# Layer 1 scan loop: the B-weighted input kept in PSUM, with the eight-bank split and its waits redrawn

A Trainium2 kernel in raw Bass, reviewed for correctness before it was run.

## The reference

~~~python
import numpy as np
import jax
import jax.numpy as jnp
def _softmax(x, axis=-1):
    return jax.nn.softmax(x, axis=axis)
def _gelu(x):
    return jax.nn.gelu(x, approximate=True)
def _silu(x):
    return jax.nn.silu(x)
def _sigmoid(x):
    return jax.nn.sigmoid(x)
def _layernorm(x, axis=-1, eps=1e-5):
    m = jnp.mean(x, axis=axis, keepdims=True)
    v = jnp.var(x, axis=axis, keepdims=True)
    return (x - m) / jnp.sqrt(v + eps)
def _scatter_add(tgt, idx, src, axis=0):
    return tgt.at[idx].add(src)
def _segment_sum(src, seg, n):
    return jax.ops.segment_sum(src, seg, n)
kernel_name = 'mk_conv_seq_d2_conv_nchw128_bf2295'
def setup_inputs(seed: int = 0):
    np.random.seed(seed)
    _w = jnp.asarray
    def _rec_inputs():
        import jax
        import jax.numpy as jnp
        _gk = jax.random.key(seed)
        x = -0.0005207 + 1.001 * jax.random.normal(jax.random.fold_in(_gk, 1), (4, 128, 64, 64), jnp.float32)
        return x
    x = _rec_inputs()
    def _L0_conv_setup():
        import jax, jax.numpy as jnp
        import numpy as np
        EPS = 1e-05
        key = jax.random.key(seed)
        ks = jax.random.split(key, 10)
        B, C, H, W = (4, 128, 64, 64)
        s = 1.0 / np.sqrt(C)
        return {'x': jax.random.normal(ks[0], (B, C, H, W), dtype=jnp.float32), 'Wq': jax.random.normal(ks[1], (C, C), dtype=jnp.float32) * s, 'bq': jax.random.normal(ks[2], (C,), dtype=jnp.float32) * 0.01, 'Wk': jax.random.normal(ks[3], (C, C), dtype=jnp.float32) * s, 'bk': jax.random.normal(ks[4], (C,), dtype=jnp.float32) * 0.01, 'Wv': jax.random.normal(ks[5], (C, C), dtype=jnp.float32) * s, 'bv': jax.random.normal(ks[6], (C,), dtype=jnp.float32) * 0.01, 'Wo': jax.random.normal(ks[7], (C, C), dtype=jnp.float32) * s, 'bo': jax.random.normal(ks[8], (C,), dtype=jnp.float32) * 0.01, 'gamma': jnp.ones((C,), dtype=jnp.float32), 'beta': jnp.zeros((C,), dtype=jnp.float32)}
    _L0_conv_all = _L0_conv_setup()
    _L0_conv_in = {k: v for k, v in _L0_conv_all.items() if k in ('Wq', 'bq', 'Wk', 'bk', 'Wv', 'bv', 'Wo', 'bo', 'gamma', 'beta', )}
    del _L0_conv_all
    def _L1_conv_setup():
        import jax, jax.numpy as jnp
        import numpy as np
        C = 128
        D_STATE = 16
        D_CONV = 4
        EXPAND = 2
        D_INNER = EXPAND * C
        DT_RANK = (C + 15) // 16
        B_SZ, H, W = (4, 64, 64)
        def _selective_scan(x, dt, A, B, Cm, D):
            b, l, d = x.shape
            def step(h, inp):
                xt, dtt, Bt, Ct = inp
                dA = jnp.exp(dtt[..., None] * A)
                h = dA * h + dtt[..., None] * Bt[:, None, :] * xt[..., None]
                y = jnp.einsum('bdn,bn->bd', h, Ct)
                return (h, y)
            h0 = jnp.zeros((b, d, A.shape[1]), x.dtype)
            xs = (x.transpose(1, 0, 2), dt.transpose(1, 0, 2), B.transpose(1, 0, 2), Cm.transpose(1, 0, 2))
            _, ys = jax.lax.scan(step, h0, xs)
            return ys.transpose(1, 0, 2) + x * D
        def _mamba(u, in_proj_w, conv1d_w, conv1d_b, x_proj_w, dt_proj_w, dt_proj_b, A_log, D, out_proj_w):
            xz = jnp.einsum('bld,ed->ble', u, in_proj_w)
            xi, z = jnp.split(xz, 2, axis=-1)
            xc = jax.lax.conv_general_dilated(xi.transpose(0, 2, 1), conv1d_w, (1,), ((D_CONV - 1, 0),), dimension_numbers=('NCH', 'OIH', 'NCH'), feature_group_count=D_INNER)
            xs = jax.nn.silu((xc + conv1d_b[None, :, None]).transpose(0, 2, 1))
            x_dbl = jnp.einsum('bld,rd->blr', xs, x_proj_w)
            dt = jax.nn.softplus(jnp.einsum('blr,dr->bld', x_dbl[..., :DT_RANK], dt_proj_w) + dt_proj_b)
            Bm = x_dbl[..., DT_RANK:DT_RANK + D_STATE]
            Cm = x_dbl[..., DT_RANK + D_STATE:]
            A = -jnp.exp(A_log)
            y = _selective_scan(xs, dt, A, Bm, Cm, D)
            y = y * jax.nn.silu(z)
            return jnp.einsum('bld,od->blo', y, out_proj_w)
        key = jax.random.key(seed)
        ks = jax.random.split(key, 12)
        n = lambda k, s, sc=0.02: jax.random.normal(k, s, dtype=jnp.float32) * sc
        return {'x': jax.random.normal(ks[0], (B_SZ, C, H, W), dtype=jnp.float32), 'conv_spatial_w': n(ks[1], (C, C, 3, 3)), 'conv_spatial_b': jnp.zeros((C,), jnp.float32), 'conv_spectral_w': n(ks[2], (2 * C, 2 * C, 1, 1)), 'conv_spectral_b': jnp.zeros((2 * C,), jnp.float32), 'in_proj_w': n(ks[3], (2 * D_INNER, C)), 'conv1d_w': n(ks[4], (D_INNER, 1, D_CONV), 0.2), 'conv1d_b': jnp.zeros((D_INNER,), jnp.float32), 'x_proj_w': n(ks[5], (DT_RANK + 2 * D_STATE, D_INNER)), 'dt_proj_w': n(ks[6], (D_INNER, DT_RANK), 0.1), 'dt_proj_b': n(ks[7], (D_INNER,), 0.1), 'A_log': jnp.log(jnp.broadcast_to(jnp.arange(1, D_STATE + 1, dtype=jnp.float32), (D_INNER, D_STATE))), 'D': jnp.ones((D_INNER,), jnp.float32), 'out_proj_w': n(ks[8], (C, D_INNER))}
    _L1_conv_all = _L1_conv_setup()
    _L1_conv_in = {k: v for k, v in _L1_conv_all.items() if k in ('conv_spatial_w', 'conv_spatial_b', 'conv_spectral_w', 'conv_spectral_b', 'in_proj_w', 'conv1d_w', 'conv1d_b', 'x_proj_w', 'dt_proj_w', 'dt_proj_b', 'A_log', 'D', 'out_proj_w', )}
    del _L1_conv_all
    return {
        "x": x,
        "L0_conv_Wq": _L0_conv_in["Wq"],
        "L0_conv_bq": _L0_conv_in["bq"],
        "L0_conv_Wk": _L0_conv_in["Wk"],
        "L0_conv_bk": _L0_conv_in["bk"],
        "L0_conv_Wv": _L0_conv_in["Wv"],
        "L0_conv_bv": _L0_conv_in["bv"],
        "L0_conv_Wo": _L0_conv_in["Wo"],
        "L0_conv_bo": _L0_conv_in["bo"],
        "L0_conv_gamma": _L0_conv_in["gamma"],
        "L0_conv_beta": _L0_conv_in["beta"],
        "L1_conv_conv_spatial_w": _L1_conv_in["conv_spatial_w"],
        "L1_conv_conv_spatial_b": _L1_conv_in["conv_spatial_b"],
        "L1_conv_conv_spectral_w": _L1_conv_in["conv_spectral_w"],
        "L1_conv_conv_spectral_b": _L1_conv_in["conv_spectral_b"],
        "L1_conv_in_proj_w": _L1_conv_in["in_proj_w"],
        "L1_conv_conv1d_w": _L1_conv_in["conv1d_w"],
        "L1_conv_conv1d_b": _L1_conv_in["conv1d_b"],
        "L1_conv_x_proj_w": _L1_conv_in["x_proj_w"],
        "L1_conv_dt_proj_w": _L1_conv_in["dt_proj_w"],
        "L1_conv_dt_proj_b": _L1_conv_in["dt_proj_b"],
        "L1_conv_A_log": _L1_conv_in["A_log"],
        "L1_conv_D": _L1_conv_in["D"],
        "L1_conv_out_proj_w": _L1_conv_in["out_proj_w"],
    }
def reference(x, L0_conv_Wq, L0_conv_bq, L0_conv_Wk, L0_conv_bk, L0_conv_Wv, L0_conv_bv, L0_conv_Wo, L0_conv_bo, L0_conv_gamma, L0_conv_beta, L1_conv_conv_spatial_w, L1_conv_conv_spatial_b, L1_conv_conv_spectral_w, L1_conv_conv_spectral_b, L1_conv_in_proj_w, L1_conv_conv1d_w, L1_conv_conv1d_b, L1_conv_x_proj_w, L1_conv_dt_proj_w, L1_conv_dt_proj_b, L1_conv_A_log, L1_conv_D, L1_conv_out_proj_w):
    import jax
    import jax.numpy as jnp
    def _L0_conv_ref(x, Wq, bq, Wk, bk, Wv, bv, Wo, bo, gamma, beta):
        import jax, jax.numpy as jnp
        import numpy as np
        EPS = 1e-05
        B, C, H, W = x.shape
        num_heads = 4
        head_dim = C // num_heads
        scale = head_dim ** (-0.5)
        x_flat = x.reshape(B, C, H * W).transpose(0, 2, 1)
        def split_heads(t):
            return t.reshape(B, H * W, num_heads, head_dim).transpose(0, 2, 1, 3)
        Q = split_heads(x_flat @ Wq + bq)
        K = split_heads(x_flat @ Wk + bk)
        V = split_heads(x_flat @ Wv + bv)
        attn = jax.nn.softmax(jnp.einsum('bhnd,bhmd->bhnm', Q, K) * scale, axis=-1)
        out = jnp.einsum('bhnm,bhmd->bhnd', attn, V)
        out = out.transpose(0, 2, 1, 3).reshape(B, H * W, C)
        out = out @ Wo + bo
        y = out + x_flat
        mu = jnp.mean(y, axis=-1, keepdims=True)
        var = jnp.mean(jnp.square(y - mu), axis=-1, keepdims=True)
        y = (y - mu) / jnp.sqrt(var + EPS) * gamma + beta
        return y.transpose(0, 2, 1).reshape(B, C, H, W)
    def _L1_conv_ref(x, conv_spatial_w, conv_spatial_b, conv_spectral_w, conv_spectral_b, in_proj_w, conv1d_w, conv1d_b, x_proj_w, dt_proj_w, dt_proj_b, A_log, D, out_proj_w):
        import jax, jax.numpy as jnp
        import numpy as np
        C = 128
        D_STATE = 16
        D_CONV = 4
        EXPAND = 2
        D_INNER = EXPAND * C
        DT_RANK = (C + 15) // 16
        B_SZ, H, W = (4, 64, 64)
        def _selective_scan(x, dt, A, B, Cm, D):
            b, l, d = x.shape
            def step(h, inp):
                xt, dtt, Bt, Ct = inp
                dA = jnp.exp(dtt[..., None] * A)
                h = dA * h + dtt[..., None] * Bt[:, None, :] * xt[..., None]
                y = jnp.einsum('bdn,bn->bd', h, Ct)
                return (h, y)
            h0 = jnp.zeros((b, d, A.shape[1]), x.dtype)
            xs = (x.transpose(1, 0, 2), dt.transpose(1, 0, 2), B.transpose(1, 0, 2), Cm.transpose(1, 0, 2))
            _, ys = jax.lax.scan(step, h0, xs)
            return ys.transpose(1, 0, 2) + x * D
        def _mamba(u, in_proj_w, conv1d_w, conv1d_b, x_proj_w, dt_proj_w, dt_proj_b, A_log, D, out_proj_w):
            xz = jnp.einsum('bld,ed->ble', u, in_proj_w)
            xi, z = jnp.split(xz, 2, axis=-1)
            xc = jax.lax.conv_general_dilated(xi.transpose(0, 2, 1), conv1d_w, (1,), ((D_CONV - 1, 0),), dimension_numbers=('NCH', 'OIH', 'NCH'), feature_group_count=D_INNER)
            xs = jax.nn.silu((xc + conv1d_b[None, :, None]).transpose(0, 2, 1))
            x_dbl = jnp.einsum('bld,rd->blr', xs, x_proj_w)
            dt = jax.nn.softplus(jnp.einsum('blr,dr->bld', x_dbl[..., :DT_RANK], dt_proj_w) + dt_proj_b)
            Bm = x_dbl[..., DT_RANK:DT_RANK + D_STATE]
            Cm = x_dbl[..., DT_RANK + D_STATE:]
            A = -jnp.exp(A_log)
            y = _selective_scan(xs, dt, A, Bm, Cm, D)
            y = y * jax.nn.silu(z)
            return jnp.einsum('bld,od->blo', y, out_proj_w)
        b, c, h, w = x.shape
        spatial = jax.lax.conv_general_dilated(x, conv_spatial_w, (1, 1), ((1, 1), (1, 1)), dimension_numbers=('NCHW', 'OIHW', 'NCHW')) + conv_spatial_b[None, :, None, None]
        u = x.transpose(0, 2, 3, 1).reshape(b, h * w, c)
        ym = _mamba(u, in_proj_w, conv1d_w, conv1d_b, x_proj_w, dt_proj_w, dt_proj_b, A_log, D, out_proj_w)
        ym = ym.reshape(b, h, w, c).transpose(0, 3, 1, 2)
        fft = jnp.fft.rfft2(x, axes=(-2, -1))
        cat = jnp.concatenate([fft.real, fft.imag], axis=1)
        fc = jnp.einsum('bchw,oc->bohw', cat, conv_spectral_w[:, :, 0, 0]) + conv_spectral_b[None, :, None, None]
        fr, fi = jnp.split(fc, 2, axis=1)
        spectral = jnp.fft.irfft2(jax.lax.complex(fr, fi), s=(h, w), axes=(-2, -1))
        return spatial + spectral + ym
    def _gn(v, G=32, eps=1e-5):
        B_, C_, H_, W_ = v.shape
        g = v.reshape(B_, G, C_ // G, H_, W_)
        m = jnp.mean(g, axis=(2, 3, 4), keepdims=True)
        s = jnp.var(g, axis=(2, 3, 4), keepdims=True)
        return ((g - m) / jnp.sqrt(s + eps)).reshape(v.shape)
    def _ln_c(v, eps=1e-6):
        m = jnp.mean(v, axis=1, keepdims=True)
        s = jnp.var(v, axis=1, keepdims=True)
        return (v - m) / jnp.sqrt(s + eps)
    def _ln_t(v, eps=1e-5):
        m = jnp.mean(v, axis=-1, keepdims=True)
        s = jnp.var(v, axis=-1, keepdims=True)
        return (v - m) / jnp.sqrt(s + eps)
    def _to_tokens(v):
        B_, C_, H_, W_ = v.shape
        return v.reshape(B_, C_, H_ * W_).transpose(0, 2, 1)
    def _from_tokens(t, like):
        B_, C_, H_, W_ = like.shape
        return t.transpose(0, 2, 1).reshape(B_, C_, H_, W_)
    x = _L0_conv_ref(x, L0_conv_Wq, L0_conv_bq, L0_conv_Wk, L0_conv_bk, L0_conv_Wv, L0_conv_bv, L0_conv_Wo, L0_conv_bo, L0_conv_gamma, L0_conv_beta)
    x = _L1_conv_ref(x, L1_conv_conv_spatial_w, L1_conv_conv_spatial_b, L1_conv_conv_spectral_w, L1_conv_conv_spectral_b, L1_conv_in_proj_w, L1_conv_conv1d_w, L1_conv_conv1d_b, L1_conv_x_proj_w, L1_conv_dt_proj_w, L1_conv_dt_proj_b, L1_conv_A_log, L1_conv_D, L1_conv_out_proj_w)
    return x
_drawn_inputs = setup_inputs
def setup_inputs(seed=0):
    import zlib
    import numpy as np
    out = dict(_drawn_inputs(seed))
    spreads = {'L0_conv_gamma': (1.0, 0.2),
     'L0_conv_beta': (0.0, 0.1),
     'L1_conv_conv_spatial_b': (0.0, 0.1),
     'L1_conv_conv_spectral_b': (0.0, 0.1),
     'L1_conv_conv1d_b': (0.0, 0.1),
     'L1_conv_D': (1.0, 0.2)}
    factors = {}
    for name, (base, spread) in spreads.items():
        noise = np.random.default_rng([zlib.crc32(name.encode()), seed]).standard_normal(out[name].shape)
        drawn = base * np.exp(spread * noise) if base else spread * noise
        out[name] = jnp.asarray(drawn.astype(out[name].dtype))
    for name, factor in factors.items():
        out[name] = (out[name] * factor).astype(out[name].dtype)
    return out
~~~

## The kernel before

This version passed the check below.

Parts that the change does not touch are left out, as marked.

~~~python
import numpy as np
import concourse.bass as bass
import concourse.mybir as mybir
from contextlib import ExitStack
F32, F32R = mybir.dt.float32, mybir.dt.float32r
ACT = mybir.ActivationFunctionType
ALU = mybir.AluOpType
AX = mybir.AxisListType
B, C, H, W = 4, 128, 64, 64
L = H * W
HEADS = 4
D = C // HEADS
SCALE = D ** -0.5
CH = 512
NCH = L // CH
NT = L // 128
PAIRS = NT // 2
QUADS = NT // 4
LN_EPS = 1e-5
LN_EXP = "natural_log_exp_and_others"
PARTS = 3 * D
SHIFT = PARTS + 2
# ... lines 23 to 48 left out
def layer0(nc, x, w, z_ext, nb=B):
    qk_split = nc.dram_tensor("qk_split", [2, 2, C, L], F32, kind="Internal").ap()
    with ExitStack() as ctx:
        def sb(name, shape, dt=F32):
            return ctx.enter_context(nc.sbuf_tensor(name, shape, dt))
        names = []
        def sem(name):
            s = ctx.enter_context(nc.semaphore(name))
            names.append(s)
            return s
        ps = ctx.enter_context(nc.psum_tensor("ps", [128, 8, CH], F32))
# ... lines 60 to 127 left out
        def project(b):
            with nc.Block() as block:
# ... lines 130 to 162 left out
                def _(pe):
                    with pe.Fori(0, NCH // 4) as k:
                        for n in range(4):
# ... lines 166 to 169 left out
                            for i in range(2):
                                nc.tensor.matmul(ps[:, 3 * r + i, :], w_sb[:, i, :], xc(n),
                                                 start=True, stop=True).then_inc(q_proj, 1)
                            for j in range(CH // 128):
                                last = nc.tensor.matmul(ps[:, 3 * r + 2, 128 * j:128 * j + 128],
                                                        xc(n)[:, 128 * j:128 * j + 128], w_sb[:, 2, :],
                                                        start=True, stop=True)
                            last.then_inc(x_used, 1)
                @block.scalar
# ... lines 179 to 221 left out
        def attend(h, nxt):
            MAX_BANK, EXP_BANK, OUT_BANK, DEN_BANK = 0, 3, 6, 7
            buf, nbuf = (h or 0) % 2 if h is not None else None, nxt % 2 if nxt is not None else None
            def over_chunks(e, part, lead=None):
                if lead:
# ... lines 227 to 232 left out
            def pair_sum(u):
                return split_buf[:, u // 4 % 2, u // 2 % 2, u % 2, :].bitcast(F32)
            def free_from(c, t):
                return c * NT + (t if t > 1 else t + 1)
            with nc.Block() as block:
                @block.sync
# ... lines 239 to 275 left out
                def _(pe):
                    def max_tile(c, r, t):
# ... lines 278 to 282 left out
                        nc.tensor.matmul(ps[:, MAX_BANK + t % 3, :], q_st[0:PARTS, nbuf, 128 * t:128 * t + 128],
                                         k_st[0:PARTS, nbuf, bass.ts(c, CH)], start=True, stop=True).then_inc(smax_ready, 1)
                    def exp_tile(c, t):
                        pe.wait_ge(exp_done, free_from(c, t))
                        nc.tensor.matmul(ps[:, EXP_BANK + t % 3, :], k_st[0:SHIFT, buf, 128 * t:128 * t + 128],
                                         q_st[0:SHIFT, buf, bass.ts(c, CH)], start=True, stop=True).then_inc(sexp_ready, 1)
                    def scores(c, r, v):
                        for t in range(4 * v, 4 * v + 4):
# ... lines 291 to 329 left out
                def _(act):
                    if h is None:
                        return
                    act.sem_inc(exp_done, 2)
                    act.sem_inc(out_read, 1)
# ... lines 335 to 337 left out
                    def part(c, r):
                        for t in range(NT):
# ... lines 340 to 344 left out
                            nc.scalar.activation(exps[:, u % 4, CH * half:CH * half + CH], ps[:, EXP_BANK + t % 3, :],
                                                 ACT.Exp, scale=SCALE).then_inc(exp_done, 1)
                            if t == 3 and (not isinstance(c, int) or c > 0):
                                read_out(c - 1)
# ... lines 349 to 355 left out
                def _(pool):
                    if h is None:
                        return
                    pool.sem_inc(av_done, 4)
                    pool.sem_inc(summed, 8)
# ... lines 361 to 367 left out
                def _(dve):
# ... lines 369 to 376 left out
                    def part(c, r):
                        for t in range(NT):
                            if nxt is not None:
                                dve.wait_ge(smax_ready, c * NT + t + 1)
                                nc.vector.tensor_reduce(mpart[:, c, t:t + 1], ps[:, MAX_BANK + t % 3, :], AX.X, ALU.max).then_inc(smax_done, 1)
                            if t == 3 and h is not None and (not isinstance(c, int) or c > 0):
                                read_den(c - 1)
# ... lines 384 to 388 left out
                    if nxt is not None:
                        dve.wait_ge(smax_done, NCH * NT + 2)
                        nc.vector.tensor_reduce(mneg[:, :], mpart[:, :, :].rearrange("p c t -> p t c"), AX.X, ALU.max,
                                                negate=True).then_inc(mneg_ready, 1)
                        dve.wait_ge(mt_ready, 1)
                        nc.vector.tensor_copy(mrow[:, 0, :], ps[0:NT, 0, 0:128]).then_inc(mrow_hi, 1)
# ... lines 395 to 410 left out
        def finish(b):
            X_IN, RECIP, NORMED, Y, CENTRED, SQUARE, RSTD = range(7)
            buf = lambda what, r: work(2 * what + r)
            Z, SCALED = range(2)
            with nc.Block() as block:
# ... lines 416 to 429 left out
                def _(pe):
                    for step in range(NCH + 3):
                        c = step
                        if c < NCH:
                            if c:
                                pe.wait_ge(log_d, c)
                            nc.tensor.matmul(ps[:, 1, :], sel_d[:, c, :], denom[:, :], start=True, stop=True).then_inc(d_ready, 1)
                            pe.wait_ge(normed, c + 2)
                            for h in range(HEADS):
                                ins = nc.tensor.matmul(ps[D * h:D * h + D, 0, :], sel_o[:, :],
                                                       heads_out[:, h, c * CH:c * CH + CH], start=True, stop=True)
                            ins.then_inc(o_ready, 1)
                        c, r = step - 1, (step - 1) % 2
                        if 0 <= c < NCH:
                            pe.wait_ge(normed, c + 3)
                            pe.wait_ge(y_ready, c + 1)
                            nc.tensor.matmul(ps[:, 2 + r, :], w_sb[:, 3, :], buf(NORMED, r), start=True, stop=True).then_inc(wo_ready, 1)
                        c, r = step - 2, step % 2
                        if 0 <= c < NCH:
                            pe.wait_ge(y_ready, c + 3)
                            pe.wait_ge(centred, c + 1)
                            nc.tensor.matmul(ps[:, 4 + r, :], ones_c[:, :], buf(Y, r), start=True, stop=True).then_inc(mean_ready, 1)
                        c, r = step - 3, (step - 3) % 2
                        if 0 <= c < NCH:
                            pe.wait_ge(squared, c + 1)
                            pe.wait_ge(rstd_ready, c + 1)
                            nc.tensor.matmul(ps[:, 6 + r, :], ones_c[:, :], buf(SQUARE, r), start=True, stop=True).then_inc(var_ready, 1)
                @block.scalar
                def _(act):
                    act.sem_inc(rstd_ready, 2)
                    nc.scalar.preload_act_table_set(LN_EXP)
                    def emit(step, par, stages):
                        if 0 in stages:
# ... lines 463 to 466 left out
                            act.wait_ge(log_d, c + 1)
                            nc.scalar.activation(buf(RECIP, r), buf(RECIP, r), ACT.Exp, scale=-1.0).then_inc(recip_d, 1)
                        if 2 in stages:
                            c, r = step - 2, par
                            act.wait_ge(centred, c + 3)
                            nc.scalar.activation(buf(SQUARE, r), buf(CENTRED, r), ACT.Square).then_inc(squared, 1)
                        if 3 in stages:
# ... lines 474 to 477 left out
                            act.wait_ge(log_v, c + 1)
                            nc.scalar.activation(buf(RSTD, r), buf(RSTD, r), ACT.Exp, scale=-0.5).then_inc(rstd_ready, 1)
                        if 4 in stages:
                            c = step - 4
# ... lines 482 to 486 left out
                def _(dve):
# ... lines 488 to 490 left out
                    def emit(step, par, stages):
                        if 0 in stages:
                            c, r = step, par
                            dve.wait_ge(o_ready, c + 1)
                            dve.wait_ge(recip_d, c + 1)
                            nc.vector.tensor_tensor(buf(NORMED, r), ps[:, 0, :], buf(RECIP, r), ALU.mult).then_inc(normed, 1)
                        if 1 in stages:
                            c, r = step - 1, (par - 1) % 2
# ... lines 499 to 507 left out
                        if 3 in stages:
                            c, r = step - 3, (par - 3) % 2
                            dve.wait_ge(rstd_ready, c + 3)
                            nc.vector.tensor_tensor(heads_out[:, SCALED, bass.ts(c, CH)], buf(CENTRED, r), buf(RSTD, r), ALU.mult
                                                    ).then_inc(scaled, 1)
                    pipelined(dve, NCH, 4, emit)
            clear(nc, finish_sems)
        def batch(b, last):
            take_v()
            for h in range(HEADS):
                if h == HEADS - 1:
                    if not last:
                        project(b + 1)
                    attend(h, None if last else 0)
                else:
                    attend(h, h + 1)
            finish(b)
        project(0)
        attend(None, 0)
        if nb > 1:
            with nc.Fori(0, nb - 1) as b:
                batch(b, False)
        batch(nb - 1, True)
def denominators():
    m = np.zeros((128, NCH, HEADS, D), np.float32)
    for c in range(NCH):
        for h in range(HEADS):
            m[16 * c + 4 * h:16 * c + 4 * h + 4, c, h] = 1
    return m.reshape(128, NCH, 128)
ST = 16
GC = 128 // ST
INNER = 2 * C
LC = 512
STEPS = L // LC
ROWS = LC // W
HALO = (ROWS + 2) * W
GROUPS = INNER // GC
RANK = 8
def layer1(nc, z_ext, w, out, nb=B):
    NIT = nb * STEPS
    with ExitStack() as ctx:
        def sb(name, shape, dt=F32):
            return ctx.enter_context(nc.sbuf_tensor(name, shape, dt))
        names = []
        def sem(name):
            s = ctx.enter_context(nc.semaphore(name))
            names.append(s)
            return s
        ps = ctx.enter_context(nc.psum_tensor("ps1", [128, 8, CH], F32))
        DT_BANK, U_BANK, Y_BANK, O_BANK, ITEM_BANK = 0, 2, 4, 5, 6
        win = sb("win", [C, 2 * INNER])
        wtap = sb("wtap", [C, 4, INNER])
        wxd = sb("wxd", [128, 2, 128])
        wdt = sb("wdt", [128, INNER])
        sel_b = sb("sel_b", [128, 128])
        sel_c = sb("sel_c", [128, 128])
        sel_g = sb("sel_g", [128, 8, 128], F32R)
        sel_y = sb("sel_y", [128, 4, 32])
        wconv = sb("wconv", [C, 9, C])
        wspec = sb("wspec", [C, 4, C])
        wmix = sb("wmix", [C, 4, C])
        hilb = sb("hilb", [128, 128])
        wout = sb("wout", [128, 2, C])
        cols = sb("cols", [128, 9])
        a_neg = sb("a_neg", [128, GROUPS])
        carry = sb("carry", [128, STEPS + 1, GROUPS])
        row0 = sb("row0", [128, STEPS, W])
        hil0 = sb("hil0", [128, W])
        za = sb("za", [128, 2, HALO])
        zp = sb("zp", [128, 2, ROWS + 2, W + 2])
        zj = sb("zj", [128, 2, LC])
        xs = sb("xs", [128, 2, 2, LC])
        gz = sb("gz", [128, 2, 2, LC])
        s_dt = sb("s_dt", [128, 2, 4, LC], F32R)
        s_u = sb("s_u", [128, 2, 4, LC], F32R)
        b_rep = sb("b_rep", [128, 2, LC])
        c_rep = sb("c_rep", [128, 2, LC])
        g_t = sb("g_t", [128, 2, LC])
        o_sb = sb("o_sb", [128, 2, LC])
        stage_j = sb("stage_j", [128, ROWS, W])
        edt = sb("edt", [128, 2, LC])
        dt = sb("dt", [128, 2, LC])
        ux = sb("ux", [128, 2, LC])
        xd = sb("xd", [128, LC])
        yt = sb("yt", [128, 2, LC])
        NDA, NBU, NHH, NHC = 8, 4, 8, 8
        d_a = sb("d_a", [128, NDA, LC])
        b_u = sb("b_u", [128, NBU, LC])
        hh = sb("hh", [128, NHH, LC])
        hc = sb("hc", [128, NHC, LC])
        loaded, mixed, a_exp, carry_zero, row_zero, halved = [sem(n) for n in (
            "loaded1", "mixed", "a_exp", "carry_zero", "row_zero", "halved")]
        NLOAD = 15 * 16
        with nc.Block() as block:
            @block.sync
            def _(sp):
                for dst, src in (
                        (win[:, :], w["win"]), (xs[:, :, :, :].rearrange("p a b c -> p (a b c)")[:, 0:4 * INNER],
                                                w["taps"].rearrange("(o k) e -> o (k e)", o=1).to_broadcast([C, 4 * INNER])),
                        (wxd[:, :, :], w["wxd"]), (wdt[:, :], w["wdt"]), (sel_b[:, :], w["sel_b"]), (sel_c[:, :], w["sel_c"]),
                        (hh[:, 0:2, :].rearrange("p a b -> p (a b)"), w["sel_g"]), (sel_y[:, :, :], w["sel_y"]),
                        (wconv[:, :, :], w["wconv"]), (wspec[:, :, :], w["wspec"]), (hilb[:, :], w["hilb"]),
                        (hil0[:, :], w["hil0"].to_broadcast([128, W])), (wout[:, :, :], w["wout"]), (cols[:, :], w["cols"]),
                        (a_neg[:, :], w["a_log"])):
                    sp.dma_start(dst, src).then_inc(loaded, 16)
                sp.wait_ge(loaded, NLOAD)
            @block.gpsimd
            def _(pool):
                pool.memset(zp[:, :, :, :], 0.0)
# ... lines 617 to 619 left out
            def _(act):
                act.wait_ge(loaded, NLOAD)
                nc.scalar.activation(a_neg[:, :], a_neg[:, :], ACT.Exp).then_inc(a_exp, 1)
                act.wait_ge(a_exp, 1)
                nc.scalar.mul(a_neg[:, :], a_neg[:, :], -1.0)
            @block.vector
            def _(dve):
                dve.wait_ge(loaded, NLOAD)
                nc.vector.tensor_copy(sel_g[:, :, :].rearrange("p a b -> p (a b)"), hh[:, 0:2, :].rearrange("p a b -> p (a b)"))
                nc.vector.tensor_tensor(wtap[:, :, :],
                                        xs[:, :, :, :].rearrange("p a b c -> p (a b c)")[:, 0:4 * INNER].rearrange("p (k e) -> p k e", k=4),
                                        win[:, 0:INNER].rearrange("p (o e) -> p o e", o=1).to_broadcast([C, 4, INNER]), ALU.mult)
                RR, RI, IR, II = range(4)
                nc.vector.tensor_tensor(wmix[:, 0, :], wspec[:, RR, :], wspec[:, II, :], ALU.add)
# ... lines 634 to 638 left out
                dve.wait_ge(row_zero, 1)
                nc.vector.tensor_scalar(row0[:, 0, :], hil0[:, :], cols[:, 8:9], None, ALU.mult).then_inc(halved, 1)
                dve.wait_ge(halved, 2)
                nc.vector.tensor_tensor(wconv[:, 4, :], wconv[:, 4, :], wmix[:, 0, :], ALU.add)
                nc.vector.tensor_tensor(row0[:, 0, 0:1], row0[:, 0, 0:1], cols[:, 7:8], ALU.add)
        clear(nc, names)
        (z_in, flipped, item, item_read, sp_log, dt_sum, u_prod, hi_ready, lo_ready,
         dt_rep, u_rep, da_ready, bu_ready, scanned, kept, hc_ready, y_done, y_added, gated, z_used, o_ready, o_copied,
         o_full, o_even, o_odd) = [sem(x) for x in (
             "z_in", "flipped", "item", "item_read", "sp_log", "dt_sum", "u_prod",
             "hi_ready", "lo_ready", "dt_rep", "u_rep", "da_ready", "bu_ready", "scanned", "kept", "hc_ready", "y_done",
             "y_added", "gated", "z_used", "o_ready", "o_copied", "o_full", "o_even", "o_odd")]
        XS, XD, DT, BI, CI, GATE, GI, NITEM = 0, 2, 3, 5, 6, 7, 9, 10
        G = GROUPS
        LEAD = 4
        def ge(e, s, value):
            if not isinstance(value, int) or value > 0:
                e.wait_ge(s, value)
        def column(g):
            half, jj, i = g // 16, g // 4 % 4, g % 4
            return 2 * half + i // 2, jj + 4 * (i % 2)
        def steps(e, prepare, emit, tail):
            for g in range(G):
                prepare(0, 0, g)
            for it in range(2):
                emit(it, it)
            with e.Fori(1, NIT // 2) as k:
                for r in range(2):
                    emit(k * 2 + r, r)
            tail()
        with nc.Block() as block:
            @block.sync
            def _(sp):
                def load(j, p):
                    jw = j if isinstance(j, int) else j % NIT
                    b, lc = jw // STEPS, jw % STEPS
                    ge(sp, z_used, j - 1)
                    ge(sp, flipped, 2 * j)
                    sp.dma_start(za[:, p, :], z_ext[b, :, bass.ds(lc * LC, HALO)]).then_inc(z_in, 16)
                    sp.dma_start(zp[:, p, :, 1:W + 1], z_ext[b, :, bass.ds(lc * LC, HALO)].rearrange("c (h w) -> c h w", w=W)).then_inc(z_in, 16)
                    last = (STEPS - 1 - lc) * LC + W
                    sp.dma_start(stage_j[:, 0:ROWS - 1, :], z_ext[b, :, bass.ds(last + W, LC - W)].rearrange("c (h w) -> c h w", w=W)).then_inc(z_in, 16)
                    sp.dma_start(stage_j[:, ROWS - 1, :], z_ext[b, :, bass.ds((STEPS - lc) % STEPS * LC + W, W)]).then_inc(z_in, 16)
# ... lines 682 to 699 left out
            def _(pe):
                def bank(n):
                    return ps[:, ITEM_BANK + n % 2, :]
                def begin(j, n):
                    ge(pe, item_read, j * NITEM + n - 1)
                def prepare(j, p, g):
                    if 1 <= g <= 7:
                        if g == 1:
                            pe.wait_ge(z_in, j * 64 + 64)
                        for n in (g - 1,) if g < 7 else (6, 7):
                            h, k = n // 4, n % 4
                            if k == 0:
# ... lines 712 to 724 left out
                    elif g in (15, 16):
                        n = DT + g - 15
                        begin(j, n)
                        pe.wait_ge(item_read, j * NITEM + XD + 1)
                        nc.tensor.matmul(bank(n), wdt[:, 128 * (g - 15):128 * (g - 15) + 128], xd[:, :], start=True, stop=True
                                         ).then_inc(item, 1)
                    elif g in (19, 20):
                        n = BI + g - 19
                        begin(j, n)
                        nc.tensor.matmul(bank(n), (sel_b, sel_c)[g - 19][:, :], xd[:, :], start=True, stop=True).then_inc(item, 1)
                    elif g in (22, 23):
                        n, h = GATE + g - 22, g - 22
                        begin(j, n)
                        nc.tensor.matmul(bank(n), win[:, INNER + 128 * h:INNER + 128 * h + 128], za[:, p, W:W + LC],
                                         start=True, stop=True).then_inc(item, 1)
                    elif g == 29:
                        begin(j, GI)
                        pe.wait_ge(flipped, j * 2 + 2)
                        for i in range(LC // 128):
                            o = bank(GI)[:, 128 * i:128 * i + 128]
                            nc.tensor.matmul(o, za[:, p, W + 128 * i:W + 128 * i + 128], wmix[:, 2, :], start=True, stop=False)
                            ins = nc.tensor.matmul(o, zj[:, p, 128 * i:128 * i + 128], wmix[:, 3, :], start=False, stop=True)
                        ins.then_inc(item, 1)
                def fill(it, p, n):
                    o = ps[:, O_BANK, :]
                    if n < 9:
                        if n == 0:
                            ge(pe, o_copied, it)
                        dy, dx = n // 3, n % 3
                        nc.tensor.matmul(o.rearrange("p (a b) -> p a b", b=W), wconv[:, n, :], zp[:, p, dy:dy + ROWS, dx:dx + W],
                                         start=(n == 0), stop=False)
                    else:
                        nc.tensor.matmul(o, wmix[:, 1, :], zj[:, p, :], start=False, stop=False).then_inc(z_used, 1)
                def fill_g(it, p):
                    for i in range(LC // 128):
                        nc.tensor.matmul(ps[:, O_BANK, 128 * i:128 * i + 128], g_t[:, p, 128 * i:128 * i + 128], hilb[:, :],
                                         start=False, stop=False)
                def sum_states(it, n):
                    pe.wait_ge(hc_ready, it * G + 4 * n + 4)
                    if n % 4 == 0:
                        ge(pe, y_added, it * 2 + n // 4)
                    for i in range(4):
                        ins = nc.tensor.matmul(ps[32 * i:32 * i + 32, Y_BANK, :], sel_y[:, n % 4, :], hc[:, (4 * n + i) % NHC, :],
                                               start=(n % 4 == 0), stop=(n % 4 == 3))
                    ins.then_inc(y_done, 1)
                def out_proj(it, i):
                    if i == 0:
                        pe.wait_ge(gated, it * 2 + 2)
                    ins = nc.tensor.matmul(ps[:, O_BANK, :], wout[:, i, :], yt[:, i, :], start=False, stop=(i == 1))
                    if i == 1:
                        ins.then_inc(o_ready, 1)
                def repeat_dt(it, p, g):
                    s, j = column(g)
                    if g == 0:
                        pe.wait_ge(lo_ready, it * 4 + 2)
                    ge(pe, da_ready, it * G + g - 1)
                    nc.tensor.matmul(ps[:, DT_BANK + g % 2, :], sel_g[:, j, :], s_dt[:, p, s, :], start=True, stop=True).then_inc(dt_rep, 1)
                def repeat_u(it, p, g):
                    s, j = column(g)
                    if g == 0:
                        pe.wait_ge(lo_ready, it * 4 + 4)
                    ge(pe, bu_ready, it * G + g - 1)
                    nc.tensor.matmul(ps[:, U_BANK + g % 2, :], sel_g[:, j, :], s_u[:, p, s, :], start=True, stop=True).then_inc(u_rep, 1)
                FILLS = (18, 21, 21, 24, 24, 25, 26, 27, 27, 28)
                def emit(it, p):
                    for g in range(G):
                        if isinstance(it, int) and it == g == 0:
                            for d in range(LEAD):
                                repeat_dt(it, p, d)
                        repeat_u(it, p, g)
                        prepare(it + 1, 1 - p, g)
                        if g in (0, 4) and not (isinstance(it, int) and it == 0):
                            sum_states(it - 1, 6 + g // 4)
                        if g in (13, 14) and not (isinstance(it, int) and it == 0):
                            out_proj(it - 1, g - 13)
                        for n in range(10):
                            if FILLS[n] == g:
                                fill(it, p, n)
                        if g == 30:
                            fill_g(it, p)
                        if g >= 8 and g % 4 == 0:
                            sum_states(it, g // 4 - 2)
                        if g + LEAD < G:
                            repeat_dt(it, p, g + LEAD)
                        else:
                            repeat_dt(it + 1, 1 - p, g + LEAD - G)
                def tail():
# ... lines 812 to 817 left out
            def _(act):
                def take(j, n):
                    act.wait_ge(item, j * NITEM + n + 1)
                    return ps[:, ITEM_BANK + n % 2, :]
                def silus(dst, j, n, bias):
                    for h in range(2):
# ... lines 824 to 828 left out
                def prepare(j, p, g):
# ... lines 830 to 834 left out
                    elif g == 10:
                        ge(act, y_added, j * 2 - 2)
                        silus(xs[:, p, :, :], j, XS, lambda h: cols[:, h:h + 1])
                    elif g == 15:
                        nc.scalar.copy(xd[:, :], take(j, XD)).then_inc(item_read, 1)
                    elif g in (19, 20):
                        h = g - 19
                        if h == 0:
                            ge(act, lo_ready, j * 4)
                        nc.scalar.activation(dt[:, h, :], take(j, DT + h), ACT.Relu, bias=cols[:, 2 + h:3 + h])
                        nc.scalar.activation(edt[:, h, :], take(j, DT + h), ACT.Abs, bias=cols[:, 2 + h:3 + h]).then_inc(item_read, 1)
                    elif g == 21:
                        act.wait_ge(item_read, j * NITEM + DT + 2)
                        nc.scalar.activation(edt[:, :, :], edt[:, :, :], ACT.Exp, scale=-1.0).then_inc(sp_log, 1)
                    elif g == 22:
                        act.wait_ge(sp_log, j * 2 + 1)
                        nc.scalar.activation(edt[:, :, :], edt[:, :, :], ACT.Ln, bias=1.0).then_inc(sp_log, 1)
                    elif g in (23, 24):
                        nc.scalar.copy((b_rep, c_rep)[g - 23][:, p, :], take(j, BI + g - 23)).then_inc(item_read, 1)
                    elif g in (25, 26):
                        act.wait_ge(dt_sum, j + 1)
                        high(j, p, s_dt, dt, g - 25)
                    elif g in (27, 28):
                        act.wait_ge(u_prod, j + 1)
                        high(j, p, s_u, ux, g - 27)
                    elif g == 29:
                        ge(act, gated, j * 2 - 2)
                        silus(gz[:, p, :, :], j, GATE, lambda h: 0.0)
                    elif g == 31:
                        nc.scalar.copy(g_t[:, p, :], take(j, GI)).then_inc(item_read, 1)
                KEEP = 6
                def last_state(it, p, g):
                    act.wait_ge(scanned, it * G + g + 1)
                    s, j = column(g)
                    nc.scalar.copy(carry[:, it % STEPS + 1, s * 8 + j:s * 8 + j + 1],
                                   hh[:, g % NHH, LC - 1:LC]).then_inc(kept, 1)
                def decay(it, g):
                    s, j = column(g)
                    act.wait_ge(dt_rep, it * G + g + 1)
                    ge(act, scanned, it * G + g - NDA + 1)
                    nc.scalar.activation(d_a[:, g % NDA, :], ps[:, DT_BANK + g % 2, :], ACT.Exp,
                                         scale=a_neg[:, s * 8 + j:s * 8 + j + 1]).then_inc(da_ready, 1)
                def emit(it, p):
                    for g in range(G):
                        decay(it, g)
                        if g >= KEEP:
                            last_state(it, p, g - KEEP)
                        elif not (isinstance(it, int) and it == 0):
                            last_state(it - 1, 1 - p, G + g - KEEP)
                        prepare(it + 1, 1 - p, g)
                        if g == 17 and not (isinstance(it, int) and it == 0):
                            output(it - 1, 1 - p)
                def output(it, p):
                    act.wait_ge(o_ready, it + 1)
                    if not (isinstance(it, int) and it < 2):
                        act.wait_ge((o_even, o_odd)[p], (it - p) * 8)
                    nc.scalar.activation(o_sb[:, p, :], ps[:, O_BANK, :], ACT.Identity, bias=cols[:, 6:7]).then_inc(o_copied, 1)
                def tail():
                    for g in range(LEAD - 2):
                        decay(NIT, g)
                    for g in range(G - KEEP, G):
                        last_state(NIT - 1, 1, g)
# ... lines 897 to 900 left out
            def _(dve):
# ... lines 902 to 906 left out
                def prepare(j, p, g):
                    if g == 20:
                        dve.wait_ge(sp_log, j * 2 + 2)
                        nc.vector.tensor_tensor(dt[:, :, :], dt[:, :, :], edt[:, :, :], ALU.add).then_inc(dt_sum, 1)
                    elif g == 21:
                        dve.wait_ge(dt_sum, j + 1)
                        nc.vector.tensor_tensor(ux[:, :, :], dt[:, :, :], xs[:, p, :, :], ALU.mult).then_inc(u_prod, 1)
                    elif g in (25, 26):
                        low(j, p, s_dt, dt, g - 25, 0)
                    elif g in (27, 28):
                        low(j, p, s_u, ux, g - 27, 1)
                def add_skip(it, p, half):
                    dve.wait_ge(y_done, it * 8 + 4 * half + 4)
                    ge(dve, o_ready, it)
                    nc.vector.scalar_tensor_tensor(yt[:, half, :], xs[:, p, half, :], cols[:, 4 + half:5 + half], ps[:, Y_BANK, :],
                                                   ALU.mult, ALU.add).then_inc(y_added, 1)
                def add_row(it, p):
                    dve.wait_ge(o_copied, it + 1)
                    nc.vector.tensor_tensor(o_sb[:, p, 0:W], o_sb[:, p, 0:W], row0[:, it % STEPS, :], ALU.add).then_inc(o_full, 1)
                def times_b(it, p, g):
                    dve.wait_ge(u_rep, it * G + g + 1)
                    if g == 0:
                        dve.wait_ge(item_read, it * NITEM + BI + 1)
                    ge(dve, scanned, it * G + g - NBU + 1)
                    nc.vector.tensor_tensor(b_u[:, g % NBU, :], ps[:, U_BANK + g % 2, :], b_rep[:, p, :], ALU.mult).then_inc(bu_ready, 1)
                def emit(it, p):
                    times_b(it, p, 0)
                    for g in range(G):
                        if g + 1 < G:
                            times_b(it, p, g + 1)
                        s, j = column(g)
                        dve.wait_ge(bu_ready, it * G + g + 1)
                        dve.wait_ge(da_ready, it * G + g + 1)
                        ge(dve, hc_ready, it * G + g - NHH + 1)
                        ge(dve, kept, it * G + g - NHH + 1)
                        nc.vector.tensor_tensor_scan(hh[:, g % NHH, :], d_a[:, g % NDA, :], b_u[:, g % NBU, :],
                                                     carry[:, it % STEPS, s * 8 + j:s * 8 + j + 1], ALU.mult, ALU.add).then_inc(scanned, 1)
                        prepare(it + 1, 1 - p, g)
                        if g == 21:
                            add_skip(it, p, 0)
                        if not (isinstance(it, int) and it == 0):
                            if g == 5:
                                add_skip(it - 1, 1 - p, 1)
                            if g == 16:
                                add_row(it - 1, 1 - p)
                def tail():
                    add_skip(NIT - 1, 1, 1)
                    add_row(NIT - 1, 1)
                steps(dve, prepare, emit, tail)
            @block.gpsimd
            def _(pool):
                def gate(it, p, half):
                    pool.wait_ge(y_added, it * 2 + half + 1)
                    pool.tensor_tensor(yt[:, half, :], yt[:, half, :], gz[:, p, half, :], ALU.mult).then_inc(gated, 1)
                def emit(it, p):
                    for g in range(G):
                        pool.wait_ge(scanned, it * G + g + 1)
                        if g == 0:
                            pool.wait_ge(item_read, it * NITEM + CI + 1)
                        ge(pool, y_done, it * 8 + (g - NHC) // 4 + 1)
                        pool.tensor_tensor(hc[:, g % NHC, :], hh[:, g % NHH, :], c_rep[:, p, :], ALU.mult).then_inc(hc_ready, 1)
                        if g == 22:
                            gate(it, p, 0)
# ... lines 970 to 975 left out
def hilbert():
    s = np.zeros(W)
    s[1:W // 2], s[W // 2 + 1:] = 1, -1
    return np.real(np.fft.ifft(1j * s[:, None] * np.fft.fft(np.eye(W), axis=0), axis=0))
def host(i):
    f = np.float32
# ... lines 982 to 998 left out
    for j in range(8):
        for h in range(2):
            m[64 * h + 8 * j + p // ST, j, p] = 1
    w["sel_g"] = m.reshape(128, 1024)
    m = np.zeros((128, 4, 32), f)
    for j in range(4):
# ... lines 1005 to 1016 left out
    w["a_log"] = c(i["L1_conv_A_log"].reshape(GROUPS, 128).T)
    return w
def build(nc, x, l0, w, out):
    z_ext = nc.dram_tensor("z_ext", [B, C, L + 2 * W], F32, kind="Internal").ap()
    layer0(nc, x, l0, z_ext)
    layer1(nc, z_ext, w, out)
def kernel(**inputs):
# ... lines 1024 to 1034 left out
    aps = {n: nc.dram_tensor(n, v.shape, mybir.dt.from_np(v.dtype), kind="ExternalInput").ap() for n, v in arrays.items()}
    out = nc.dram_tensor("out", (B, C, L), F32, kind="ExternalOutput").ap()
    build(nc, aps["in_x"], {n: aps["in_" + n] for n in l0}, {n: aps["in_" + n] for n in w}, out)
    r = run_bass_kernel_spmd(nc, [arrays], core_ids=[0])
    return r.results[0]["out"].reshape(B, C, H, W)
~~~

## The change

The change drops the SBUF buffer `b_u` and lets `times_b` multiply in place in PSUM, so `tensor_tensor_scan` reads its additive operand straight from the bank that the repeat matmul filled. Each U bank now stays occupied until the scan ends, so U gets three banks (`NU = 3`) and the dt repeat shrinks to one bank. `repeat_u` waits on `scanned` through `u_bank_free`, which finds the previous user of a bank even though 32 groups do not divide by three. `repeat_dt` waits for the immediately preceding exponential, since only one DT bank is left.

~~~diff
--- before.py
+++ after.py
@@ -553,9 +553,10 @@
             s = ctx.enter_context(nc.semaphore(name))
             names.append(s)
             return s
         ps = ctx.enter_context(nc.psum_tensor("ps1", [128, 8, CH], F32))
-        DT_BANK, U_BANK, Y_BANK, O_BANK, ITEM_BANK = 0, 2, 4, 5, 6
+        DT_BANK, U_BANK, Y_BANK, O_BANK, ITEM_BANK = 0, 1, 4, 5, 6
+        NU = 3
         win = sb("win", [C, 2 * INNER])
         wtap = sb("wtap", [C, 4, INNER])
         wxd = sb("wxd", [128, 2, 128])
         wdt = sb("wdt", [128, INNER])
@@ -589,11 +590,10 @@
         dt = sb("dt", [128, 2, LC])
         ux = sb("ux", [128, 2, LC])
         xd = sb("xd", [128, LC])
         yt = sb("yt", [128, 2, LC])
-        NDA, NBU, NHH, NHC = 8, 4, 8, 8
+        NDA, NHH, NHC = 8, 8, 8
         d_a = sb("d_a", [128, NDA, LC])
-        b_u = sb("b_u", [128, NBU, LC])
         hh = sb("hh", [128, NHH, LC])
         hc = sb("hc", [128, NHC, LC])
         loaded, mixed, a_exp, carry_zero, row_zero, halved = [sem(n) for n in (
             "loaded1", "mixed", "a_exp", "carry_zero", "row_zero", "halved")]
@@ -656,8 +656,11 @@
                 e.wait_ge(s, value)
         def column(g):
             half, jj, i = g // 16, g // 4 % 4, g % 4
             return 2 * half + i // 2, jj + 4 * (i % 2)
+        def u_bank_free(it, g):
+            before = g - NU if g >= NU else max(k for k in range(G) if k % NU == g % NU) - G
+            return it * G + before + 1
         def steps(e, prepare, emit, tail):
             for g in range(G):
                 prepare(0, 0, g)
             for it in range(2):
@@ -776,16 +779,16 @@
                 def repeat_dt(it, p, g):
                     s, j = column(g)
                     if g == 0:
                         pe.wait_ge(lo_ready, it * 4 + 2)
-                    ge(pe, da_ready, it * G + g - 1)
-                    nc.tensor.matmul(ps[:, DT_BANK + g % 2, :], sel_g[:, j, :], s_dt[:, p, s, :], start=True, stop=True).then_inc(dt_rep, 1)
+                    ge(pe, da_ready, it * G + g)
+                    nc.tensor.matmul(ps[:, DT_BANK, :], sel_g[:, j, :], s_dt[:, p, s, :], start=True, stop=True).then_inc(dt_rep, 1)
                 def repeat_u(it, p, g):
                     s, j = column(g)
                     if g == 0:
                         pe.wait_ge(lo_ready, it * 4 + 4)
-                    ge(pe, bu_ready, it * G + g - 1)
-                    nc.tensor.matmul(ps[:, U_BANK + g % 2, :], sel_g[:, j, :], s_u[:, p, s, :], start=True, stop=True).then_inc(u_rep, 1)
+                    ge(pe, scanned, u_bank_free(it, g))
+                    nc.tensor.matmul(ps[:, U_BANK + g % NU, :], sel_g[:, j, :], s_u[:, p, s, :], start=True, stop=True).then_inc(u_rep, 1)
                 FILLS = (18, 21, 21, 24, 24, 25, 26, 27, 27, 28)
                 def emit(it, p):
                     for g in range(G):
                         if isinstance(it, int) and it == g == 0:
@@ -871,9 +874,9 @@
                 def decay(it, g):
                     s, j = column(g)
                     act.wait_ge(dt_rep, it * G + g + 1)
                     ge(act, scanned, it * G + g - NDA + 1)
-                    nc.scalar.activation(d_a[:, g % NDA, :], ps[:, DT_BANK + g % 2, :], ACT.Exp,
+                    nc.scalar.activation(d_a[:, g % NDA, :], ps[:, DT_BANK, :], ACT.Exp,
                                          scale=a_neg[:, s * 8 + j:s * 8 + j + 1]).then_inc(da_ready, 1)
                 def emit(it, p):
                     for g in range(G):
                         decay(it, g)
@@ -926,10 +929,10 @@
                 def times_b(it, p, g):
                     dve.wait_ge(u_rep, it * G + g + 1)
                     if g == 0:
                         dve.wait_ge(item_read, it * NITEM + BI + 1)
-                    ge(dve, scanned, it * G + g - NBU + 1)
-                    nc.vector.tensor_tensor(b_u[:, g % NBU, :], ps[:, U_BANK + g % 2, :], b_rep[:, p, :], ALU.mult).then_inc(bu_ready, 1)
+                    bu = ps[:, U_BANK + g % NU, :]
+                    nc.vector.tensor_tensor(bu, bu, b_rep[:, p, :], ALU.mult).then_inc(bu_ready, 1)
                 def emit(it, p):
                     times_b(it, p, 0)
                     for g in range(G):
                         if g + 1 < G:
@@ -938,9 +941,9 @@
                         dve.wait_ge(bu_ready, it * G + g + 1)
                         dve.wait_ge(da_ready, it * G + g + 1)
                         ge(dve, hc_ready, it * G + g - NHH + 1)
                         ge(dve, kept, it * G + g - NHH + 1)
-                        nc.vector.tensor_tensor_scan(hh[:, g % NHH, :], d_a[:, g % NDA, :], b_u[:, g % NBU, :],
+                        nc.vector.tensor_tensor_scan(hh[:, g % NHH, :], d_a[:, g % NDA, :], ps[:, U_BANK + g % NU, :],
                                                      carry[:, it % STEPS, s * 8 + j:s * 8 + j + 1], ALU.mult, ALU.add).then_inc(scanned, 1)
                         prepare(it + 1, 1 - p, g)
                         if g == 21:
                             add_skip(it, p, 0)
~~~

## The check

The check is the build for the chip, then a run in the instruction-level simulator with its race detector on. The run must end, and the outputs must be finite and agree with the reference within bounds. The ways it can end:

A. it passes
B. a data race: two accesses to the same memory (SBUF, PSUM or DRAM) that nothing orders, a PSUM bank conflict among them
C. a semaphore race: a wait that different increments can meet, or an increment or clear that is not ordered with a wait and can change what the wait sees
D. deadlock or hang: instructions wait on each other for ever, whether the build finds the cycle, the simulator stops, or the run times out
E. NaN or inf turns up in an output or on the way
F. wrong values: finite, but they differ from the reference by more than the check allows
G. a read of memory that was never written or still holds another tile's data, or an access out of bounds
H. the build refuses the kernel: no space, an operand or instruction that the hardware rules do not allow, or a check of the builder such as low-precision accumulation
I. the chip stops the program with an error

## The review, before the run

**U banks 1 to 3.** PE writes a bank, DVE rewrites it in `times_b`, and DVE reads it in the scan. `times_b` waits `u_rep >= it*G+g+1`, and the scan waits `bu_ready >= it*G+g+1`. PE reuses the bank after `ge(pe, scanned, u_bank_free(it, g))`.
- For g >= 3 the wait is for scan g-3.
- For g = 0, 1, 2 the previous users are groups 30, 31 and 29 of the last trip. The values are it\*32-1, it\*32 and it\*32-2, which are right. On trip 0 they are all <= 0 and skipped.
- DVE step g needs `repeat_u(g+1)`, which needs scan g-2, already issued. There is no cycle.

**Bank map.** DT is 0, U is 1 to 3, Y is 4, O is 5 and items are 6 and 7. Nothing overlaps.

**Operand rules.** `tensor_tensor(bu, bu, b_rep)` and the scan each take one PSUM input and one SBUF tensor input, in fp32 and starting at partition 0. The Trainium skill's PSUM page allows VectorE one PSUM tensor input and 4-byte PSUM writes, so both are legal. The arithmetic is unchanged.

**DT bank 0.** `repeat_dt` waits `da_ready >= it*G+g`, so exponential g-1 has read the bank before matmul g overwrites it. `decay` waits `dt_rep >= it*G+g+1`. There is no bank conflict.

**Steady-state liveness of the tighter wait.** At step g, PE issues `repeat_dt(g+4)`, which needs `decay(g+3)` and therefore ACT step g+2 finished. ACT's `prepare` at step a may then depend only on PE `prepare` steps up to a-2.
- XS: PE 7 to ACT 10.
- DT: PE 15/16 to ACT 19/20.
- B/C: PE 19/20 to ACT 23/24.
- Gate: PE 22/23 to ACT 29.
- GI: PE 29 to ACT 31, which just fits because PE's `prepare` precedes `repeat_dt` in the step.
- XD is read at ACT 15. Its PE step is in lines left out and must be 13 or earlier.
- ACT waits on DVE (`dt_sum`, `u_prod`) and on `last_state(g-6)`; these reach back far enough.

**End of the loop.** This place deserves the least trust. PE's `emit` always runs four groups ahead, with no guard on the last trip: `repeat_dt(it + 1, 1 - p, g + LEAD - G)`. Trip NIT-1 therefore issues `repeat_dt(NIT, 0..3)`. NIT is 4\*8 = 32 and G is 32, so NIT\*G = 1024.
- The old wait was `it*G + g - 1`, so the last matmul needed `da_ready >= 1026`.
- ACT's tail supplies `for g in range(LEAD - 2): decay(NIT, g)`, which is two extra exponentials. With the 1024 from the trips, `da_ready` ends at 1026, exactly what the old code needed.
- The new wait is `it*G + g`. The four targets are 1024, 1025, 1026 and 1027.
- `decay(NIT, 0)` and `decay(NIT, 1)` satisfy the first three. The fourth needs `decay(NIT, 2)`, and the diff leaves `LEAD - 2` as it was.

`da_ready` therefore stops at 1026 while PE waits for 1027 at step 31 of the last trip. That wait stands before PE's tail, where the last `sum_states` and `out_proj` must sit. Without them `y_done` never reaches 256, DVE stops in `add_skip(NIT - 1, 1, 1)`, and Pool's last gate has no `y_added`. `o_ready` never reaches 32, so the last output is never copied or stored. No other visible instruction increments `da_ready`. The bound had to become `LEAD - 1`.

**Other buffers.** `d_a` still has eight slots guarded by `scanned`. The slots of `hh` and `hc` keep their guards. `b_rep`, `s_u` and `s_dt` alternate by parity as before. Every PSUM read follows a matmul with `start=True`, so no unwritten data is read.

Chances: A 4%, B 2%, C 1%, D 89%, E 0.5%, F 1%, G 0.5%, H 1.5%, I 0.5%.

Forecast: D

## The result

The version deadlocked.

~~~text
DeadlockException: Deadlock detected!
simulate(): machine quiescent with 8 timeline(s) still parked — deadlock:
  core 0 I-22919: parked on SemWait { wait: SyncWait { sync_type: semaphore, id: 187, ant_name: Some("o_full"), wait_mode: sem_ge_imm, wait_value: Some(32), wait_reg: None }, receive_overhead_ns: 0 }
  core 0 I-24114: parked on DeviceAcquire { device: Engine { engine: PE, component: WAIT_STAGE }, role: OTHER, parts: DeviceParts { mask: 65535, mode: 0 } }
  core 0 I-24114: parked on SemWait { wait: SyncWait { sync_type: semaphore, id: 176, ant_name: Some("da_ready"), wait_mode: sem_ge_reg, wait_value: None, wait_reg: Some("PE_tmp_24111") }, receive_overhead_ns: 29 }
  core 0 I-24115: parked on DeviceAcquire { device: Engine { engine: PE, component: WAIT_STAGE }, role: OTHER, parts: DeviceParts { mask: 65535, mode: 0 } }
  core 0 I-25658: parked on SemWait { wait: SyncWait { sync_type: semaphore, id: 185, ant_name: Some("o_ready"), wait_mode: sem_ge_imm, wait_value: Some(32), wait_reg: None }, receive_overhead_ns: 4 }
  core 0 I-27261: parked on SemWait { wait: SyncWait { sync_type: semaphore, id: 181, ant_name: Some("y_done"), wait_mode: sem_ge_imm, wait_value: Some(256), wait_reg: None }, receive_overhead_ns: 11 }
  core 0 I-27861: parked on SemWait { wait: SyncWait { sync_type: semaphore, id: 182, ant_name: Some("y_added"), wait_mode: sem_ge_imm, wait_value: Some(64), wait_reg: None }, receive_overhead_ns: 35 }
  core 0 I-27866: parked on DeviceAcquire { device: Engine { engine: Pool, component: WAIT_STAGE }, role: OTHER, parts: DeviceParts { mask: 65535, mode: 0 } }
  The program has branches, so an instruction said to be still to come may never run.
  Core 0: PE is stuck at I-24114 (Matmult, kernel.py:784): da_ready (Sem176) is 1026 and must be >= 1027. Everything found on this core that adds to it has run; ACT I-25644 (Activation, kernel.py:878) is the last in program order.
  Core 0: SP is stuck at I-22919 (DMACopy, kernel.py:688): o_full (Sem187) is 31 and must be >= 32. DVE I-27264 (TensorTensor, kernel.py:928) would add 1, but comes 2 instructions after I-27261, where DVE is stuck.
  Core 0: PL is stuck at I-27861 (TensorTensor, kernel.py:963): y_added (Sem182) is 63 and must be >= 64. DVE I-27262 (TensorScalarPtr, kernel.py:924) would add 1, but comes 1 instruction after I-27261, where DVE is stuck.
[cut]
~~~

## The repair

A later version passed the same check. Against the failing version:

~~~diff
--- before.py
+++ after.py
@@ -887,19 +887,19 @@
                         prepare(it + 1, 1 - p, g)
                         if g == 17 and not (isinstance(it, int) and it == 0):
                             output(it - 1, 1 - p)
                 def output(it, p):
                     act.wait_ge(o_ready, it + 1)
                     if not (isinstance(it, int) and it < 2):
                         act.wait_ge((o_even, o_odd)[p], (it - p) * 8)
                     nc.scalar.activation(o_sb[:, p, :], ps[:, O_BANK, :], ACT.Identity, bias=cols[:, 6:7]).then_inc(o_copied, 1)
                 def tail():
-                    for g in range(LEAD - 2):
+                    for g in range(LEAD - 1):
                         decay(NIT, g)
                     for g in range(G - KEEP, G):
                         last_state(NIT - 1, 1, g)
                     output(NIT - 1, 1)
                 nc.scalar.preload_act_table_set(LN_EXP)
                 steps(act, prepare, emit, tail)
             @block.vector
             def _(dve):
                 def low(j, p, stack, src, part, n):
~~~

## Why

**The lines.** The fault is in a count at the end of the loop, where PE runs ahead of ACT. PE's `emit` closes every step with a dt repeat four groups ahead: `repeat_dt(it, p, g + LEAD)`, or `repeat_dt(it + 1, 1 - p, g + LEAD - G)` near the end of a trip. Nothing limits this on the last trip.

ACT's tail answers the overrun with `for g in range(LEAD - 2): decay(NIT, g)`. The change cut the DT banks from two to one and tightened PE's wait from `it * G + g - 1` to `it * G + g`, but left this bound alone.

**The arithmetic.**
- NIT is 4 \* 8 = 32 and G is 32, so the trips hold 1024 groups. Number each group m = it\*G + g, starting at 0.
- PE issues four lead matmuls on trip 0 and then one per step: 1028 in all, with the last at m = 1027.
- Matmul m used to wait for `da_ready >= m - 1`; it now waits for `da_ready >= m`.
- ACT increments `da_ready` 1024 times in the trips and twice in its tail: 1026 in all.

The old final target was 1026, met exactly. The new one is 1027. The tool reports "da_ready (Sem176) is 1026 and must be >= 1027" and "Everything found on this core that adds to it has run". It names ACT's Activation at kernel.py:878, the one in `decay`, as the last in program order.

Only m = 1027 has the target 1027, so PE stands at `repeat_dt(NIT, 3)`, issued in step 31 of trip 31. The wait mode `sem_ge_reg` agrees with a target computed inside the `Fori` loop.

**The chain.** In code order, PE's stuck matmul is the last of the loop and precedes PE's `tail`. In ACT's code the two extra `decay` calls come first, then the `last_state` calls, then `output(NIT - 1, 1)`. ACT has passed the `decay` calls and waits for `o_ready` 32. No instruction still ahead of it would raise `da_ready`.

Up to step 31 of trip 31, PE has issued 31 \* 8 + 6 = 254 `sum_states` calls. DVE's tail waits for `y_done` 256. Pool's last gate is behind DVE (`y_added` 63 of 64), and so is SP's last store (`o_full` 31 of 32). All of these follow from PE's wait.

**The repair.** Its one changed line makes the bound `range(LEAD - 1)`. `decay(NIT, 2)` raises `da_ready` to 1027, and PE goes on. This opens no new cycle: that `decay` waits for `dt_rep >= 1027`, which matmul m = 1026 supplies before the stuck one, and for `scanned >= 1019`, a group of the last trip whose `repeat_u` PE has already issued.

It is a cure. PE's wait is a true guard on the single DT bank and stays in place; the added exponential reads the bank before the last matmul overwrites it. Its result goes to slot 1026 % 8 = 2 of `d_a`, and no later scan reads it. The tail bound is LEAD minus the number of DT banks: 4 - 2 before, 4 - 1 now.

The in-place multiply in PSUM, `NU = 3`, `u_bank_free` and the scan's PSUM operand take no part in the stuck waits, though the third U bank is what left DT with one. The repair does not touch them, and the later version passes.

**Not settled.** The value of `y_done` is not in the printed part of the message, so 254 is a count from code. PE's tail is among the lines left out. Ending PE's lead early on the last trip would be another repair; not run.

## On a chip

It would harm a chip too: PE would wait for a semaphore value that no instruction ever produces, so the kernel would never end and the execute would time out. This rests on the count in the code and on the Trainium skill's "Debugging Trainium Hangs", which lists unsatisfiable semaphore waits among the usual causes of kernel hangs; no chip run is shown.

## The review in hindsight

The review named the fault, the semaphore and both numbers, and chose the right letter. The deciding step was to follow PE's lead past the last trip: "The four targets are 1024, 1025, 1026 and 1027", set against ACT's supply, "`da_ready` ends at 1026, exactly what the old code needed". Showing that the old count was met exactly made it plain that a wait stricter by one could not be met by an unchanged tail. The predicted chain through `y_done`, `y_added` and `o_ready` matches the parked instructions, and "The bound had to become `LEAD - 1`" is the repair.

One step was thinner than it reads. For the U banks, "There is no cycle" rests on `repeat_u(g+1)` needing scan g-2, "already issued". That scan itself waits for `hc_ready`, `kept` and `da_ready`, and the paragraph does not follow these. The later version's pass shows that no cycle lay there.

## What to carry to other kernels

When a ring of buffers is made shorter and a producer's wait grows stricter by one, count the semaphore at the last trip as well as in steady state. A producer that runs ahead of its loop with no guard on the last trip leaves extra items, and if it waits for a free slot before each, the consumer's tail must take at least as many as exceed the ring's slots. Constants in the tail, such as the 2 in `range(LEAD - 2)`, can be the ring's depth written as a number; look for them whenever the depth changes.
